# A change to a kernel

A Trainium2 kernel in raw Bass. Each change is traced through the code before it is run; then its result is given, and at the end why.

## The inputs

The reference program's inputs, by name, type and shape:

~~~text
L0_attn_x: float32 [8, 256, 128]
L0_attn_Wq: float32 [512, 128]
L0_attn_Wk: float32 [512, 128]
L0_attn_Wv: float32 [1024, 128]
L0_attn_Wg: float32 [1024, 128]
L0_attn_Wo: float32 [128, 1024]
L0_attn_gn_weight: float32 [1024]
L0_attn_gn_bias: float32 [1024]
L0_ffn_ln1_g: float32 [128]
L0_ffn_ln1_b: float32 [128]
L0_ffn_w_qkv: float32 [128, 384]
L0_ffn_b_qkv: float32 [384]
L0_ffn_w_o: float32 [128, 128]
L0_ffn_b_o: float32 [128]
L0_ffn_ln2_g: float32 [128]
L0_ffn_ln2_b: float32 [128]
L0_ffn_gate_w: float32 [128, 8]
L0_ffn_gate_b: float32 [8]
L0_ffn_W1: float32 [8, 128, 512]
L0_ffn_b1: float32 [8, 512]
L0_ffn_W2: float32 [8, 512, 128]
L0_ffn_b2: float32 [8, 128]
~~~

## The kernel

This version passes the check below. Parts that the changes do not touch are left out, as marked.

~~~python
from contextlib import ExitStack
import numpy as np
import concourse.bass as bass
from concourse import mybir
F32 = mybir.dt.float32
F32R = mybir.dt.float32r
U32 = mybir.dt.uint32
ALU = mybir.AluOpType
ACT = mybir.ActivationFunctionType
AX = mybir.AxisListType
P = 128
SEQ = 256
D = 128
# ... lines 14 to 20 left out
E, FT = 8, 4
HR, DR = 8, 64
# ... lines 23 to 89 left out
def build(nc, a, out):
# ... lines 91 to 96 left out
    with ctx:
# ... lines 98 to 131 left out
        sel = picked.enter_context(nc.sbuf_tensor("sel", [P, 2, 2, GA, P], F32R))
# ... lines 133 to 150 left out
        before = sb("before", [1, E, E])
# ... lines 152 to 189 left out
        ou = sb("ou", [P, 2, SEQ])
        bvb = ou[:, 0, 0:P]
        rec = sb("rec", [P, 2, 2, 4])
        o_tm = sb("o_tm", [P, CT, D])
        oT = sb("oT", [P, CH])
        x1 = sb("x1", [P, CT, D])
        st2 = sb("st2", [P, CT, 6])
        mv2 = sb("mv2", [P, CT, 2])
        r2 = sb("r2", [P, CT])
        h2n = oT
        lg = sb("lg", [P, CT, E])
        top = sb("top", [P, CT, 8])
        tix = sb("tix", [P, CT, 8], U32)
        tif = sb("tif", [P, CT, 2])
        dv = sb("dv", [P, CT])
        ev = sb("ev", [P, CT])
        den = sb("den", [P, 2, CT])
        ffn_only.close()
        scope[0] = ctx
        oh = sb("oh", [P, 2, 2, P])
        on = sb("on", [P, 2, SEQ])
        sg1 = sb("sg1", [P, HR, SEQ])
        zh = sb("zh", [P, SEQ], F32R)
        zl = sb("zl", [P, SEQ], F32R)
        th = sb("th", [P, 2, 2 * SEQ])
        qkr = [sb("qr", [P, 2, 4, SEQ]), sb("kr", [P, 2, 4, SEQ])]
        swap = sb("swap", [P, 2, 4, SEQ])
        sgT = [sb("sg0", [P, HR, SEQ]), sg1]
        ps = ctx.enter_context(nc.psum_tensor("ps", [P, 8, 512], F32))
        xs_d = nc.dram_tensor("xs", [XPAGES * P, DW], U32, kind="Internal").ap()
        os_d = nc.dram_tensor("os", [4 * NTOK + XPAGES * P, D], F32, kind="Internal").ap()
        ld = {k: ctx.enter_context(nc.semaphore("ld_" + k)) for k in ("x0", "x", "w", "late", "moe", "rwin", "r", "blank")}
        zeroed = sg("zeroed", 0)
        rw_high = sg("rw_high", 0)
        rw_low = sg("rw_low", 0)
        bob = sg("bob", 0)
        picks = sg("picks", 7)
        f = {k: sg("f_" + k, v) for k, v in dict(
            stat=8, rstd=1, xn=4, z=4, xnb=1, hTp=1, hT=1, qkp=2, hi=2, low=2, spread=8, strip_q=4, strip_k=4, vps=1, vaug=1,
            s_ps=16, smax=16, mTp=8, qm=8, st_ps=16, pexp=16, pv=8, ou=8, oqp=8, rec=8, o_tm=8, oTp=1, oT=1,
            x1p=1, x1=1, stat2=8, rstd2=1, z2=5, h2Tp=1, h2n=1, lgp=1, lg=1, top=4, tix=4, dv=2, ev=1, gw=4, one=2, taken=1, cum=4,
            half=1, x1c=4, x_done=4, chain=6, chain2=1).items()}
        m = {k: sg("m_" + k, v) for k, v in dict(
            start=4, rankp=1, pick=1, lim=1, slotf=1, sidx=1, table=16, eid=1, page=1,
            xTp=TILES, xT=TILES, ws=TILES, zps=TILES, hid=FT * TILES, outp=TILES, osb=TILES).items()}
        scattered = [sg("scattered%d" % i, 16 * 2 * CT) for i in range(2)]
        xl = [sg("xl%d" % i, 0) for i in range(8)]
        xo = [sg("xo%d" % i, 0) for i in range(8)]
        gathered = [sg("gat%d" % i, 16) for i in range(8)]
        r = {k: sg("r_" + k, v) for k, v in dict(
            stat=8, rstd=1, z=4, chain_z=1).items()}
        r.update({k: sg("r_" + k, v) for k, v in dict(
            zTp=1, zT=1, zh=1, zl=1, qkp=4, qk=4, swap_q=64, swap_k=64, swap_sin=4, cos=4, rot=4, vp=4, vr=4, gp=4, th=4, sgT=4, scp=8, sc=8, op=8, ost=16, omv=16,
            chain=8, ors=8, shift=8, oh=16, ohTp=8, on=8, yT=8, wop=1, x_done=1).items()})
        swapped = r["swap_q"], r["swap_k"]
        stored = ctx.enter_context(nc.semaphore("stored"))
        passed = ctx.enter_context(nc.semaphore("passed"))
        x_flat = x_sb[:].rearrange("p n d -> p (n d)")
        x_tok = x_d.rearrange("b (t p) d -> p (b t) d", p=P)
        out_tok = out.rearrange("b (t p) d -> p (b t) d", p=P)
        c_iota, c_page = route[:, 0:E], route[:, E:2 * E]
        c_thr = route[0:1, 2 * E:2 * E + E * TT].rearrange("p (e i) -> p e i", i=TT)
        c_below = route[0:1, 2 * E + E * TT:2 * E + E * TT + E * E].rearrange("p (e k) -> p e k", k=E)
        c_tile = route[0:1, 2 * E + E * TT + E * E:]
        NLD_W, NLD_LATE, NLD_MOE, NLD_R = 6, 5, 2, 5
        block = ctx.enter_context(nc.Block())
        def run_ffn(e, eng, rnd):
            n0 = rnd * NCH
            if rnd == 0:
                eng.pre(e, 0)
            eng.head(e, n0)
            for n in range(n0, n0 + NCH):
                eng.steps(e, n)
        def opens(n):
            return n % NCH == 0
        def closes(n):
            return n % NCH == NCH - 1
        def following(n, s):
            if s < 7:
                return n, s + 1
            return None if closes(n) else (n + 1, 0)
        def preceding(n, s):
# ... lines 272 to 277 stand in the diff
            start_ret(e, ret)
            run_ret(e, ret)
            run_ffn(e, ffn, 1)
            moe.experts(e, 1)
        def x_part(c, t):
            return x_flat[:, (c * CT + t) * D:(c * CT + t + 1) * D]
        def score_banks(u):
            return slice(0, 2) if u % 2 == 0 else slice(6, 8)
        HT, Q, K, V = 0, 2, 4, 7
        CHAIN = dict(merged=1, attended=3, rows2=4, halved=5, head2=5, logits=6, route=7)
        CLOSING = dict(merged=1, attended=2, rows2=3, halved=7, head2=4, logits=5, route=6)
        def chain(n):
            return CLOSING if closes(n) else CHAIN
        def ranked(n, s):
            return {(2, 6): n - 2, (3, 0): n - 2, (3, 7): n - 1}.get((n % NCH, s))
        RANKED_AT = 64
        def rank_bank(n):
            return ps[:, 5, RANKED_AT:RANKED_AT + (CT + 1) * E]
        AT = {piece: t for t, piece in enumerate(("out_t", "merged", "attended", "rows2", "head2", "logits", "route", "ranks", "table"))}
        SPREAD = {3: ((0, 0), (0, 1)), 4: ((0, 2), (0, 3)), 5: ((1, 0), (1, 1)), 6: ((1, 2), (1, 3))}
        FIRST_SPREAD = tuple((k, g) for g in range(GA) for k in range(2))
        FIRST_BANK = {HT: 0, Q: 6, K: 7, V: 1}
        def extra_bank(e_n, slot, first):
            return FIRST_BANK[slot] if first else 5
        def first_spread_bank(i):
            return (2, 3, 5)[i % 3]
        PROJ, OUT = 13, (13, 14)
        SIN, ADD = (15, 16, 17, 18), (19, 20, 21, 22)
        SILU = (23, 24, 25, 26)
        PLAN = (((0,), (1,)), ((2,), (3,)), ((4,), (5,)), ((SILU[0], 6), (SIN[0], SILU[1])),
                ((7, SIN[1]), (OUT[0], SIN[2])), ((8, SILU[2], SIN[3]), (OUT[1], ADD[0])),
                ((SILU[3], 9, ADD[1]), (10, ADD[2])), ((11, ADD[3]), (12,)))
        FIRST = (*range(7), SILU[0], 7, SILU[1], 8, SILU[2], 9, SILU[3], 10, 11, 12, *SIN, *ADD)
        LAG = 4
        def start_ret(e, eng):
            for p in FIRST:
                eng.piece(e, 0, 0, 0, p)
        def run_ret(e, eng):
            for c in range(NCH):
                eng.steps(e, c, range(2 * HR + (LAG if c == NCH - 1 else 0)), c > 0, c < NCH - 1)
            for p in OUT:
                eng.piece(e, 2 * NCH - 1, NCH - 1, 1, p)
        def planned(e, eng, c, u, gap, before, after):
            for p in PLAN[u % HR][gap] if u < 2 * HR else ():
                half = u // HR
                if p not in OUT and (half == 0 or after):
                    eng.piece(e, 2 * c + 1 + half, c + half, 1 - half, p)
                if p in OUT and (half == 1 or before):
                    eng.piece(e, 2 * c - 1 + half, c - 1 + half, 1 - half, p)
        def on_way(u, before):
            return u < 2 * HR and (u >= 0 or before)
        def wait_earlier(e, sig, n, k):
            if sig(n, k) > 0:
                e.wait_ge(sig.sem, sig(n, k))
        def stage_of(t):
            return max(i for i in range(len(PAGES)) if PAGE0[i] <= t)
        def scatter_done(e, n):
            e.wait_ge(scattered[n % 2].sem, scattered[n % 2](n // 2 + 1, 0))
        class SpMoe:
            @staticmethod
            def load(e, rnd, t):
                k, i = rnd * TILES + t, stage_of(t)
                if t == PAGE0[i]:
                    for c in range(KNOWN[i - 1] if i else 0, KNOWN[i]):
                        scatter_done(e, rnd * NCH + c)
                    e.wait_ge(m["page"].sem, rnd * len(PAGES) + i + 1)
                if k >= 8:
                    e.wait_ge(m["xTp"].sem, k - 7)
                    e.wait_ge(xo[k % 8].sem, 16 * (k // 8))
                page = e.value_load(pidx[0:1, t:t + 1], min_val=0, max_val=XPAGES - 1)
                e.dma_start(xt[:, k % 8, :].bitcast(U32), xs_d[bass.ds(page * P, P), :]).then_inc(xl[k % 8].sem, 16)
            @staticmethod
            def experts(e, rnd):
                for t in range(TILES):
                    SpMoe.load(e, rnd, t)
            @staticmethod
# ... lines 354 to 416 left out
        class PoolFfn:
# ... lines 418 to 467 left out
            def steps(e, n):
# ... lines 469 to 488 left out
                if closes(n):
# ... lines 490 to 590 left out
        class DveFfn:
# ... lines 592 to 602 left out
            @staticmethod
            def pre(e, n):
                DveFfn.stats(e, n)
                DveFfn.rows(e, n)
            @staticmethod
            def low_part(e, n, k, first=False):
                e.wait_ge(f["hi"].sem, f["hi"](n, k + 1))
                e.scalar_tensor_tensor(low[:, k, :], ps[:, extra_bank(n, (Q, K)[k], first), :], vec[:, BQK + k:BQK + k + 1], hi[:, k, :].bitcast(F32),
                                       ALU.add, ALU.subtract).then_inc(f["low"].sem, 1)
            @staticmethod
            def weigh(e, n, s):
                bb, g = divmod(s, GA)
                e.wait_ge(f["oqp"].sem, f["oqp"](n, s + 1))
                o = ps[:, 4, SEQ:2 * SEQ].rearrange("p (q j k) -> p q j k", q=2, k=32)
                e.reciprocal(rec[:, s % 2, :, :], o[:, :, :, DK]).then_inc(f["rec"].sem, 1)
                e.wait_ge(f["rec"].sem, f["rec"](n, s + 1))
                e.tensor_tensor(o_tm[:, 2 * bb:2 * bb + 2, 32 * g:32 * g + 32].rearrange("p q (j k) -> p q j k", k=DK), o[:, :, :, 0:DK],
                                rec[:, s % 2, :, :].unsqueeze(3).broadcast_to([P, 2, 4, DK]), ALU.mult).then_inc(f["o_tm"].sem, 1)
            @staticmethod
            def biggest(e, n, s, pr):
                e.wait_ge(f["s_ps"].sem, f["s_ps"](n, 2 * s + pr + 1))
                e.tensor_reduce(msp[:, s % 2, :, 64 * pr + AUG:64 * pr + AUG + 33:32].rearrange("p q j -> p j q"),
                                ps[:, score_banks(2 * s + pr), :].rearrange("p j (q k) -> p j q k", q=2), AX.X, ALU.max, negate=True).then_inc(f["smax"].sem, 1)
            @staticmethod
            def attended(e, n):
                x1c = x1[:].rearrange("p t d -> p (t d)")
                bank = 4 if closes(n) else 5
                e.wait_ge(f["x1p"].sem, f["x1p"](n, 1))
                e.wait_ge(f["xnb"].sem, f["xnb"](n, 1))
                e.tensor_tensor(x1c, ps[:, bank, :], xn[:, n % 2, :, :].rearrange("p t d -> p (t d)"), ALU.add).then_inc(f["x1"].sem, 1)
            @staticmethod
            def stats2(e, n):
                e.wait_ge(f["x1"].sem, f["x1"](n, 1))
                norm_stats(e, n, lambda t: x1[:, t, :], st2, mv2, f["stat2"])
            @staticmethod
            def rows2(e, n):
                e.wait_ge(f["stat2"].sem, f["stat2"](n, 8))
                e.wait_ge(f["rstd2"].sem, f["rstd2"](n, 1))
                if n >= 2:
                    scatter_done(e, n - 2)
                for t in range(CT):
                    e.tensor_scalar(rows[:, n % 2, :, t, 0:D], x1[:, t, :].unsqueeze(1).broadcast_to([P, 2, D]), mv2[:, t, 0:1], r2[:, t:t + 1],
                                    ALU.subtract, ALU.mult).then_inc(f["z2"].sem, 1)
                if n == 0:
                    e.wait_ge(ld["late"], 16 * NLD_LATE)
                c = n % NCH
                e.tensor_copy(rows[:, n % 2, :, :, D:D + 1].bitcast(U32), tok[:, n // NCH, :, CT * c:CT * c + CT].unsqueeze(3)).then_inc(f["z2"].sem, 1)
            @staticmethod
            def halved(e, n):
                xc = x_flat[:, n % NCH * CH:(n % NCH + 1) * CH]
                e.scalar_tensor_tensor(xc, x1[:].rearrange("p t d -> p (t d)"), 0.5, xc, ALU.mult, ALU.add).then_inc(f["half"].sem, 1)
            @staticmethod
            def head(e, n):
                if n == 0:
                    e.wait_ge(ld["w"], 16 * NLD_W)
                    e.wait_ge(zeroed.sem, 4)
                    e.tensor_copy(bvb[:], vec[:, BV:BV + 1].broadcast_to([P, P])).then_inc(bob.sem, 1)
                if n == 0:
                    e.wait_ge(ld["x"], 16)
                DveFfn.stats(e, n + 1)
                DveFfn.low_part(e, n, 0, True)
                DveFfn.low_part(e, n, 1, True)
                for i, (k, g) in enumerate(FIRST_SPREAD):
                    if k:
                        e.wait_ge(f["spread"].sem, f["spread"](n, i + 1))
                        e.tensor_scalar(kp[:, n % 2, g, :], ps[:, first_spread_bank(i), :], vec[:, BAUG + 1:BAUG + 2], None, ALU.add).then_inc(f["strip_k"].sem, 1)
                if n == 0:
                    e.wait_ge(bob.sem, 2)
                    e.tensor_tensor(bo_bc[:], bo_bc[:], ps[:, 4, 0:D], ALU.add).then_inc(bob.sem, 1)
                DveFfn.biggest(e, n, 0, 0)
                DveFfn.biggest(e, n, 0, 1)
                DveFfn.rows(e, n + 1)
            @staticmethod
            def steps(e, n):
                old = None if opens(n) else n - 1
                new = None if closes(n) else n + 1
# ... lines 679 to 690 stand in the diff
                        DveFfn.low_part(e, new, 0)
                    if s == K and new is not None:
                        DveFfn.low_part(e, new, 1)
                    if known is not None:
                        e.wait_ge(m["rankp"].sem, m["rankp"](known, 1))
                    if s == at["logits"] and old is not None:
                        DveFfn.logits(e, old)
                    if known is not None:
                        DveMoe.picked(e, known)
                        DveMoe.slots(e, known)
                    if s == 1 and n % NCH < NCH - 2:
                        DveFfn.stats(e, n + 2)
                    if s == 2 and n % NCH < NCH - 2:
                        DveFfn.rows(e, n + 2)
                    if s == at["attended"] and old is not None:
                        DveFfn.stats2(e, old)
                    if s == at["rows2"] and old is not None:
                        DveFfn.rows2(e, old)
                    if s == at["halved"] and old is not None:
                        DveFfn.halved(e, old)
                    if s == at["logits"] and old is not None:
                        DveFfn.choose(e, old)
                    if s == at["route"] and old is not None:
                        DveFfn.route(e, old)
                    if closes(n) and s == 1:
                        DveMoe.table(e, n // NCH, 0, 0)
                    if closes(n) and s == 4:
                        DveMoe.table(e, n // NCH, 0, 1)
                    if n == 0:
# ... lines 720 to 727 stand in the diff
                    DveFfn.weigh(e, n, 7)
                if t == AT["attended"]:
                    DveFfn.attended(e, n)
                    DveFfn.stats2(e, n)
                if t == AT["rows2"]:
                    DveFfn.rows2(e, n)
                if t == AT["merged"]:
                    DveMoe.table(e, n // NCH, 1, 0)
                if t == AT["head2"]:
                    DveMoe.table(e, n // NCH, 1, 1)
                if t == AT["logits"]:
                    DveFfn.logits(e, n)
                    DveFfn.choose(e, n)
                if t == AT["route"]:
                    DveFfn.route(e, n)
                if t == AT["ranks"]:
                    DveMoe.picked(e, n)
                    DveMoe.slots(e, n)
                if t == AT["table"]:
                    DveMoe.table(e, n // NCH, 2, 0)
                if t == AT["table"] + 1:
                    DveMoe.table(e, n // NCH, 2, 1)
                if t == AT["table"] + 2:
                    DveFfn.halved(e, n)
            @staticmethod
            def split_low(e, s):
                e.wait_ge(rw_high.sem, s + 1)
                e.tensor_tensor(rwl[:, 2 * s:2 * s + 2, :], rw_in[:, 2 * s:2 * s + 2, :], rwh[:, 2 * s:2 * s + 2, :].bitcast(F32), ALU.subtract).then_inc(rw_low.sem, 1)
            @staticmethod
            def logits(e, n):
                if n == 0:
                    e.wait_ge(ld["late"], 16 * NLD_LATE)
                e.wait_ge(f["lgp"].sem, f["lgp"](n, 1))
                e.tensor_tensor(lg[:], ps[:, 4 if closes(n) else 5, 0:CT * E].rearrange("p (t x) -> p t x", x=E), gb_bc[:].unsqueeze(1).broadcast_to([P, CT, E]), ALU.add).then_inc(f["lg"].sem, 1)
            @staticmethod
            def choose(e, n):
                e.wait_ge(f["lg"].sem, f["lg"](n, 1))
                e.sem_inc(passed)
                for t in range(CT):
                    e.max(top[:, t, :], lg[:, t, :]).then_inc(f["top"].sem, 1)
                e.wait_ge(f["top"].sem, f["top"](n, 4))
                e.tensor_tensor(dv[:], top[:, :, 1], top[:, :, 0], ALU.subtract).then_inc(f["dv"].sem, 1)
                for t in range(CT):
                    e.max_index(tix[:, t, :], top[:, t, :], lg[:, t, :]).then_inc(f["tix"].sem, 1)
                e.wait_ge(f["tix"].sem, f["tix"](n, 4))
                e.tensor_copy(tif[:], tix[:, :, 0:2]).then_inc(f["dv"].sem, 1)
            @staticmethod
            def route(e, n):
                c = n % NCH
                mine = slice(CT * c, CT * c + CT)
                if n == 0:
                    for dst in (cum[:, 0, :], over[:, :, TT], nxt[:]):
                        e.tensor_copy(dst, c_page[0:dst.shape[0], :]).then_inc(m["start"].sem, 1)
                    e.memset(shift[:], 0.0).then_inc(m["start"].sem, 1)
                    e.wait_ge(m["start"].sem, 4)
                e.wait_ge(f["dv"].sem, f["dv"](n, 2))
                for i in range(2):
                    e.tensor_tensor(oh8[:, i, :, :], c_iota.unsqueeze(1).broadcast_to([P, CT, E]), tif[:, :, i:i + 1].broadcast_to([P, CT, E]),
                                    ALU.is_equal).then_inc(f["one"].sem, 1)
                e.wait_ge(f["one"].sem, f["one"](n, 2))
                e.tensor_tensor(taken[:], oh8[:, 0, :, :], oh8[:, 1, :, :], ALU.add).then_inc(f["taken"].sem, 1)
                e.wait_ge(f["taken"].sem, f["taken"](n, 1))
                for t in range(CT):
                    if t or c:
                        e.wait_ge(f["cum"].sem, f["cum"](n, t))
                    e.tensor_tensor(cum[:, CT * c + t + 1, :], cum[:, CT * c + t, :], taken[:, t, :], ALU.add).then_inc(f["cum"].sem, 1)
        expert = {}
        class DveMoe:
            @staticmethod
            def picked(e, n):
                e.wait_ge(m["rankp"].sem, m["rankp"](n, 1))
                src = rank_bank(n)
                e.tensor_tensor(pick[:], oh8[:], src[:, 0:CT * E].rearrange("p (t x) -> p t x", x=E).unsqueeze(1).broadcast_to([P, 2, CT, E]),
                                ALU.mult).then_inc(m["pick"].sem, 1)
                e.tensor_copy(lim[:], src[0:1, CT * E:]).then_inc(m["lim"].sem, 1)
            @staticmethod
# ... lines 804 to 809 left out
            def table(e, rnd, i, part):
# ... lines 811 to 814 left out
                def known(k):
                    e.wait_ge(sig.sem, sig(G, k))
                if part == 0:
                    if G:
                        known(0)
# ... lines 820 to 822 left out
                    known(1)
                    e.tensor_reduce(last_page[:], over[:], AX.X, ALU.add).then_inc(sig.sem, 1)
                    known(2)
                    e.tensor_tensor(fresh[:], last_page[:], nxt[:], ALU.subtract).then_inc(sig.sem, 1)
                    known(3)
                    e.tensor_tensor(before[:], fresh[:].unsqueeze(1).broadcast_to([1, E, E]), c_below, ALU.mult).then_inc(sig.sem, 1)
                    known(4)
                    e.tensor_reduce(first[:], before[:], AX.X, ALU.add).then_inc(sig.sem, 1)
                    return
                known(5)
# ... lines 833 to 835 left out
                known(6)
                e.tensor_reduce(eidf[:, 0:NP], past[:, 0:NP, :], AX.X, ALU.add).then_inc(sig.sem, 1)
                known(7)
                e.tensor_tensor(step[:], shift[:, 1:], shift[:, 0:E], ALU.subtract).then_inc(sig.sem, 1)
                known(8)
                e.tensor_scalar(eidx[:, mine], eidf[:, 0:NP], 1.0, -1.0, ALU.mult, ALU.add).then_inc(m["eid"].sem, 1)
                known(9)
                e.tensor_tensor(moved[:, 0:NP, :], past[:, 0:NP, :], step[:].unsqueeze(1).broadcast_to([1, NP, E]), ALU.mult).then_inc(sig.sem, 1)
                known(10)
                e.tensor_reduce(pagef[:, 0:NP], moved[:, 0:NP, :], AX.X, ALU.add).then_inc(sig.sem, 1)
                known(11)
# ... lines 847 to 849 left out
                else:
                    e.tensor_scalar(used[:], first[:], -1.0, float(NP), ALU.mult, ALU.add).then_inc(sig.sem, 1)
                    known(12)
                    e.tensor_scalar(used[:], used[:], 0.0, None, ALU.max).then_inc(sig.sem, 1)
                    known(13)
                    e.tensor_tensor(used[:], used[:], fresh[:], ALU.min).then_inc(sig.sem, 1)
                    known(14)
# ... lines 857 to 888 left out
            def experts(e, rnd):
                n = rnd * NCH + NCH - 1
                for t in range(TILES + 1):
# ... lines 892 to 895 left out
                    DveFfn.last_chunk(e, n, t)
# ... lines 897 to 906 left out
        class DveRet:
# ... lines 908 to 948 left out
            def steps(e, c, steps, before, after):
# ... lines 950 to 967 left out
                for u in steps:
# ... lines 969 to 982 left out
                    if u == 2 and not after:
                        e.wait_ge(r["x_done"].sem, CB)
                        DveFfn.stats(e, NCH)
                    if u == 5 and not after:
                        DveFfn.rows(e, NCH)
        @block.vector
        def _(e):
            e.wait_ge(ld["x0"], 16)
            run(e, DveFfn, DveMoe, DveRet)
        class ActFfn:
# ... lines 993 to 1014 left out
            def evac_out(e, n, s):
                e.wait_ge(f["pv"].sem, f["pv"](n, s + 1))
                wait_earlier(e, f["oqp"], n, s - 1)
                e.activation(ou[:, s % 2, :], ps[:, 4, 0:SEQ], ACT.Identity).then_inc(f["ou"].sem, 1)
# ... lines 1019 to 1047 left out
            def steps(e, n):
                old = None if opens(n) else n - 1
                new = None if closes(n) else n + 1
# ... lines 1051 to 1055 left out
                for s in range(8):
                    behind = preceding(n, s)
# ... lines 1058 to 1074 left out
                    if behind:
                        ActFfn.evac_out(e, *behind)
# ... lines 1077 to 1159 left out
                    if on_way(u - 3, before):
                        affine(u - 3)
                    planned(e, ActRet, c, u, 1, before, after)
        @block.scalar
        def _(e):
            e.wait_ge(zeroed.sem, 1)
            e.activation(ev[:], mhalf[:], ACT.Exp)
            run(e, ActFfn, ActMoe, ActRet)
        def transposes(e, dst, src, sig):
            for t in range(CT):
                last = e.transpose(dst(t), src(t), ident[:])
            last.then_inc(sig.sem, 1)
        class PeFfn:
            @staticmethod
            def pre(e, n):
                pass
            @staticmethod
            def head_t(e, n, first=False):
                e.wait_ge(f["z"].sem, f["z"](n, 4))
                transposes(e, lambda t: ps[:, extra_bank(n, HT, first), t * P:(t + 1) * P], lambda t: z[:, t, :], f["hTp"])
            @staticmethod
            def query_key(e, n, k, first=False):
                e.matmul(ps[:, extra_bank(n, (Q, K)[k], first), :], wqk[:, k, :], hT[:], start=True, stop=True).then_inc(f["qkp"].sem, 1)
            @staticmethod
            def value_rows(e, n, first=False):
                for t in range(CT):
                    last = e.matmul(ps[:, extra_bank(n, V, first), t * D:(t + 1) * D], hT[:, t * P:(t + 1) * P], wv[:], start=True, stop=True)
                last.then_inc(f["vps"].sem, 1)
            @staticmethod
            def spread(e, n, k, g, bank):
                for part, src in enumerate((hi, low)):
                    last = e.matmul(ps[:, bank, :], sel[:, k, part, g, :], src[:, k, :], start=(part == 0), stop=(part == 1))
                last.then_inc(f["spread"].sem, 1)
            @staticmethod
            def maxima_t(e, n, s):
                e.wait_ge(f["smax"].sem, f["smax"](n, 2 * s + 2))
                for q in range(2):
                    last = e.transpose(ps[:, 5, q * P:(q + 1) * P], msp[:, s % 2, q, :], ident[:])
                last.then_inc(f["mTp"].sem, 1)
            @staticmethod
            def scores(e, n, s):
                bb, g = divmod(s, GA)
                lo = bb * SEQ
                if opens(n) and s == 0:
                    e.wait_ge(f["vaug"].sem, f["vaug"](n, 1))
                    e.wait_ge(f["strip_q"].sem, f["strip_q"](n, GA))
                    e.wait_ge(f["strip_k"].sem, f["strip_k"](n, GA))
                wait_earlier(e, f["smax"], n, 2 * s)
                for q in range(2):
                    for u in range(2):
                        for jj in range(2):
                            j = 32 * (2 * u + jj)
                            last = e.matmul(ps[:, 6 * u + jj, q * SEQ:(q + 1) * SEQ], qp[j:j + 32, n % 2, g, lo + q * P:lo + (q + 1) * P],
                                            kp[j:j + 32, n % 2, g, lo:lo + SEQ], start=True, stop=True)
                        if q:
                            last.then_inc(f["s_ps"].sem, 1)
            @staticmethod
            def scores_t(e, n, s, pr):
                bb, g = divmod(s, GA)
                lo = bb * SEQ
                u = 2 * s + pr
                wait_earlier(e, f["pexp"], n, u)
                if pr == 0:
                    e.wait_ge(f["qm"].sem, f["qm"](n, s + 1))
                for q in range(2):
                    for jj in range(2):
                        j = 32 * (2 * pr + jj)
                        last = e.matmul(ps[:, 2 + jj, q * SEQ:(q + 1) * SEQ], kp[j:j + 32, n % 2, g, lo + q * P:lo + (q + 1) * P],
                                        qm[j:j + 32, s % 2, :], start=True, stop=True)
                last.then_inc(f["st_ps"].sem, 1)
            @staticmethod
            def values(e, n, s):
                bb, g = divmod(s, GA)
                e.wait_ge(f["pexp"].sem, f["pexp"](n, 2 * s + 2))
                if n == 0 and s == 0:
                    e.wait_ge(bob.sem, 3)
# ... lines 1236 to 1242 stand in the diff
                        last = e.matmul(ps[32 * j:32 * j + 32, 4, 0:SEQ], vaug[:, n % 2, at:at + 32], pt[:, (2 * s + j // 2) % 4, j % 2, k * SEQ:(k + 1) * SEQ],
                                        start=(k == 0), stop=(k == 1), tile_position=(0, 32 * j))
                last.then_inc(f["pv"].sem, 1)
# ... lines 1246 to 1251 stand in the diff
            @staticmethod
            def merged(e, n):
                e.wait_ge(f["o_tm"].sem, f["o_tm"](n, 8))
                transposes(e, lambda t: ps[:, 5, t * P:(t + 1) * P], lambda t: o_tm[:, t, :], f["oTp"])
            @staticmethod
            def attended(e, n, bank):
                e.wait_ge(f["oT"].sem, f["oT"](n, 1))
                for t in range(CT):
                    last = e.matmul(ps[:, bank, t * D:(t + 1) * D], oT[:, t * P:(t + 1) * P], wo[:], start=True, stop=True)
                last.then_inc(f["x1p"].sem, 1)
            @staticmethod
            def head2_t(e, n):
                e.wait_ge(f["z2"].sem, f["z2"](n, 5))
                transposes(e, lambda t: ps[:, 5, t * P:(t + 1) * P], lambda t: rows[:, n % 2, 0, t, 0:D], f["h2Tp"])
            @staticmethod
            def logits(e, n, bank):
                if n == 0:
                    e.wait_ge(ld["late"], 16 * NLD_LATE)
                e.wait_ge(f["h2n"].sem, f["h2n"](n, 1))
                for t in range(CT):
                    last = e.matmul(ps[:, bank, t * E:(t + 1) * E], h2n[:, t * P:(t + 1) * P], gate_w[:], start=True, stop=True)
                last.then_inc(f["lgp"].sem, 1)
            @staticmethod
            def head(e, n):
                if n == 0:
                    e.wait_ge(ld["w"], 16 * NLD_W)
                PeFfn.head_t(e, n, True)
                if n == 0:
                    e.wait_ge(bob.sem, 1)
                    e.wait_ge(zeroed.sem, 4)
                    e.matmul(ps[:, 4, 0:D], bvb[:], wo[:], start=True, stop=True).then_inc(bob.sem, 1)
                e.wait_ge(f["hT"].sem, f["hT"](n, 1))
                PeFfn.query_key(e, n, 0, True)
                PeFfn.query_key(e, n, 1, True)
                PeFfn.value_rows(e, n, True)
                e.wait_ge(picks.sem, picks(n // NCH, 7))
                e.wait_ge(f["low"].sem, f["low"](n, 2))
                for i, (k, g) in enumerate(FIRST_SPREAD):
                    if i >= 3:
                        before_k, before_g = FIRST_SPREAD[i - 3]
                        evacuated = (f["strip_q"], f["strip_k"])[before_k]
                        e.wait_ge(evacuated.sem, evacuated(n, before_g + 1))
                    PeFfn.spread(e, n, k, g, first_spread_bank(i))
                PeFfn.scores(e, n, 0)
            @staticmethod
            def extra(e, n, s):
                old = None if opens(n) else n - 1
                new = None if closes(n) else n + 1
                at, known = chain(n), ranked(n, s)
                if s == HT and new is not None:
                    PeFfn.head_t(e, new)
                if s == Q and new is not None:
                    e.wait_ge(f["hT"].sem, f["hT"](new, 1))
                    PeFfn.query_key(e, new, 0)
                if s == K and new is not None:
                    PeFfn.query_key(e, new, 1)
                if s == V and new is not None:
                    PeFfn.value_rows(e, new)
                if s == at["merged"] and old is not None:
                    PeFfn.merged(e, old)
                if s == at["attended"] and old is not None:
                    PeFfn.attended(e, old, 5)
                if s == at["head2"] and old is not None:
                    PeFfn.head2_t(e, old)
                if s == at["logits"] and old is not None:
                    PeFfn.logits(e, old, 5)
                if known is not None:
                    PeMoe.ranks(e, known)
            @staticmethod
            def extra_done(e, n, s):
                old = None if opens(n) else n - 1
                new = None if closes(n) else n + 1
                at, known = chain(n), ranked(n, s)
                if s == HT and new is not None:
                    e.wait_ge(f["hT"].sem, f["hT"](new, 1))
                if s == Q and new is not None:
                    e.wait_ge(f["low"].sem, f["low"](new, 1))
                if s == K and new is not None:
                    e.wait_ge(f["low"].sem, f["low"](new, 2))
                if s == V and new is not None:
                    e.wait_ge(f["vaug"].sem, f["vaug"](new, 1))
                if s == at["merged"] and old is not None:
                    e.wait_ge(f["oT"].sem, f["oT"](old, 1))
                if s == at["attended"] and old is not None:
                    e.wait_ge(f["x1"].sem, f["x1"](old, 1))
                if s == at["head2"] and old is not None:
                    e.wait_ge(f["h2n"].sem, f["h2n"](old, 1))
                if s == at["logits"] and old is not None:
                    e.wait_ge(f["lg"].sem, f["lg"](old, 1))
                if known is not None:
                    e.wait_ge(m["pick"].sem, m["pick"](known, 1))
                    e.wait_ge(m["lim"].sem, m["lim"](known, 1))
            @staticmethod
            def steps(e, n):
                new = None if closes(n) else n + 1
                for s in range(8):
                    ahead, behind = following(n, s), preceding(n, s)
                    PeFfn.maxima_t(e, n, s)
                    if new is not None and s - 1 in SPREAD:
                        k, g = SPREAD[s - 1][1]
                        evacuated = (f["strip_q"], f["strip_k"])[k]
# ... lines 1353 to 1358 stand in the diff
                        PeFfn.values(e, *behind)
                    PeFfn.scores_t(e, n, s, 1)
                    if new is not None and s in SPREAD:
                        e.wait_ge(f["smax"].sem, f["smax"](ahead[0], 2 * ahead[1] + 1))
# ... lines 1363 to 1370 stand in the diff
                if t == AT["out_t"]:
                    PeFfn.out_t(e, n, 7)
                if t == AT["merged"]:
                    PeFfn.merged(e, n)
                if t == AT["attended"]:
                    PeFfn.attended(e, n, 4)
                if t == AT["head2"]:
                    PeFfn.head2_t(e, n)
                if t == AT["logits"]:
                    PeFfn.logits(e, n, 4)
                if t == AT["ranks"]:
                    PeMoe.ranks(e, n)
        class PeMoe:
            @staticmethod
            def ranks(e, n):
                dst, c = rank_bank(n), n % NCH
                e.wait_ge(f["cum"].sem, f["cum"](n, 4))
                e.matmul(dst, sums[:, 1, :], cum[:, CT * c:CT * c + CT + 1, :].rearrange("p t x -> p (t x)"), start=True, stop=False)
                e.matmul(dst[:, 0:CT * E], sums[:, 0, :], taken[:].rearrange("p t x -> p (t x)"), start=False, stop=True).then_inc(m["rankp"].sem, 1)
            @staticmethod
            def turned(e, rnd, t):
                k = rnd * TILES + t
                e.wait_ge(xl[k % 8].sem, 16 * (k // 8 + 1))
                if t >= 2:
                    e.wait_ge(m["xT"].sem, k - 1)
                e.transpose(ps[:, 6 + t % 2, 0:P], xt[:, k % 8, 0:D], ident[:]).then_inc(m["xTp"].sem, 1)
            @staticmethod
            def hidden(e, rnd, t):
                k = rnd * TILES + t
                e.wait_ge(m["xT"].sem, k + 1)
                e.wait_ge(m["ws"].sem, k + 1)
                for i in range(FT):
                    last = e.matmul(ps[:, t % 2, i * P:(i + 1) * P], ws[:, k % 4, i * P:(i + 1) * P], hTe[:, t % 2, :], start=True, stop=True)
                last.then_inc(m["zps"].sem, 1)
            @staticmethod
            def out(e, rnd, t):
                k, s = rnd * TILES + t, stage_of(t)
                if t == 0:
                    e.wait_ge(ld["moe"], 16 * NLD_MOE * (rnd + 1))
                if t == PAGE0[s]:
                    e.wait_ge(m["eid"].sem, rnd * len(PAGES) + s + 1)
                x = e.value_load(eidx[0:1, t:t + 1], min_val=0, max_val=E - 1)
                e.wait_ge(m["hid"].sem, FT * (k + 1))
                if t >= 2:
                    e.wait_ge(m["osb"].sem, k - 1)
                for i in range(FT):
                    last = e.matmul(ps[:, 2 + t % 2, 0:D], hid[:, t % 2, i, :],
                                    wpack[:, bass.ds(x, 1), WW2 + i * D:WW2 + (i + 1) * D].rearrange("p o w -> p (o w)"), start=(i == 0), stop=(i == FT - 1))
                last.then_inc(m["outp"].sem, 1)
            @staticmethod
            def experts(e, rnd):
                n = rnd * NCH + NCH - 1
                PeMoe.turned(e, rnd, 0)
                for t in range(TILES + 1):
                    if t + 1 < TILES:
                        PeMoe.turned(e, rnd, t + 1)
                    if t < TILES:
                        PeMoe.hidden(e, rnd, t)
                    if t == 0:
                        PeFfn.values(e, n, 7)
                    if t:
                        PeMoe.out(e, rnd, t - 1)
                    PeFfn.last_chunk(e, n, t)
        class PeRet:
            @staticmethod
            def released(e, s, p):
                if p <= 4:
                    e.wait_ge(r["qk"].sem, r["qk"](s, p))
                elif p <= 8:
                    e.wait_ge(r["sgT"].sem, r["sgT"](s, p - 4))
                else:
                    e.wait_ge(r["vr"].sem, r["vr"](s, p - 8))
            @staticmethod
            def piece(e, s, c, bb, p):
                if p in OUT:
# ... lines 1446 to 1448 left out
                    for h in range(HR):
                        last = e.matmul(ps[:, 5, t * D:(t + 1) * D], yT[:, bb, h, t * P:(t + 1) * P], rwo[:, h, :], start=(h == 0), stop=(h == HR - 1))
                    if t == 1:
                        last.then_inc(r["wop"].sem, 1)
# ... lines 1453 to 1460 left out
                if p == 0:
# ... lines 1462 to 1465 left out
                    for t in range(2):
                        last = e.transpose(ps[:, 5, t * P:(t + 1) * P], z[:, 2 * bb + t, :], ident[:])
                    last.then_inc(r["zTp"].sem, 1)
                elif p <= 4:
                    if p == 1:
                        e.wait_ge(r["zT"].sem, r["zT"](s, 1))
                    for k in range(2):
                        last = e.matmul(bank[:, k * SEQ:(k + 1) * SEQ], rw[:, 2 * (p - 1) + k, :], zT[:], start=True, stop=True)
                    last.then_inc(r["qkp"].sem, 1)
                elif p <= 8:
# ... lines 1476 to 1479 left out
                    for k in range(2):
                        for i, (w, x) in enumerate(((rwh, zh), (rwl, zh), (rwh, zl))):
                            last = e.matmul(bank[:, k * SEQ:(k + 1) * SEQ], w[:, 8 + 2 * (p - 5) + k, :], x[:], start=(i == 0), stop=(i == 2))
                    last.then_inc(r["gp"].sem, 1)
                else:
                    t, half = divmod(p - 9, 2)
                    for i, (w, x) in enumerate(((rwh, zh), (rwl, zh), (rwh, zl))):
                        last = e.matmul(bank, x[:, t * P:(t + 1) * P], w[:, 4 * half:4 * half + 4, :].rearrange("p k o -> p (k o)"),
                                        start=(i == 0), stop=(i == 2))
                    last.then_inc(r["vp"].sem, 1)
            @staticmethod
            def steps(e, c, steps, before, after):
                def scores(u):
# ... lines 1493 to 1496 left out
                    for lo, hi_, at in ((0, SEQ, 0), (P, SEQ, SEQ)):
                        for k in range(2):
                            j = DR * k
                            last = e.matmul(ps[:, k, at:at + hi_ - lo], qkr[1][j:j + DR, bb, hp, lo:lo + P], qkr[0][j:j + DR, bb, hp, lo:hi_], start=True, stop=True)
                            if at:
                                last.then_inc(r["scp"].sem, 1)
# ... lines 1503 to 1514 left out
                def normed_t(u):
                    e.wait_ge(r["oh"].sem, r["oh"](2 * c, 2 * u + 2))
                    wait_earlier(e, r["on"], 2 * c, u)
                    for q in range(2):
                        last = e.transpose(ps[:, 4, q * P:(q + 1) * P], oh[:, u % 2, q, :], ident[:])
                    last.then_inc(r["ohTp"].sem, 1)
# ... lines 1521 to 1530 left out
        def _(e):
            run(e, PeFfn, PeMoe, PeRet)
# ... lines 1533 to 1545 left out
~~~

## The check

Each version is built for the chip and then run in the instruction-level simulator with its race detector on. The run must end, and the outputs must be finite and agree with the reference within bounds. A version can fail by a data race, a semaphore race, a deadlock, NaN or inf, wrong values, a read of memory that it has not written, or a refusal by the build. The simulator fills memory that was never written with NaN and refuses most reads of bytes that still belong to an earlier tile.

## Change 1, to the kernel above

~~~diff
--- before.py
+++ after.py
@@ -272,6 +272,11 @@
             if s:
                 return n, s - 1
             return None if opens(n) else (n - 1, 7)
+        def two_back(n, s):
+            last = preceding(n, s) if s != 1 else None
+            return preceding(*last) if last else None
+        def settled(n, s):
+            return preceding(n, s) if s == 0 or (closes(n) and s == 7) else None
         def run(e, ffn, moe, ret):
             run_ffn(e, ffn, 0)
             moe.experts(e, 0)
@@ -679,12 +684,14 @@
                 at = chain(n)
                 for s in range(8):
                     bb, g = divmod(s, GA)
-                    ahead, behind, known = following(n, s), preceding(n, s), ranked(n, s)
+                    ahead, known = following(n, s), ranked(n, s)
                     e.wait_ge(f["mTp"].sem, f["mTp"](n, s + 1))
                     e.tensor_tensor(qm[:, s % 2, :], ps[:, 5, 0:SEQ], qp[:, n % 2, g, bb * SEQ:(bb + 1) * SEQ].bitcast(F32), ALU.add).then_inc(f["qm"].sem, 1)
                     if ahead:
                         DveFfn.biggest(e, *ahead, 0)
                         DveFfn.biggest(e, *ahead, 1)
+                    if two_back(n, s):
+                        DveFfn.weigh(e, *two_back(n, s))
                     if s == at["attended"] and old is not None:
                         DveFfn.attended(e, old)
                     if s == Q and new is not None:
@@ -720,8 +727,8 @@
                         DveFfn.split_low(e, s)
                     if closes(n) and s >= 5:
                         DveMoe.stage(e, n // NCH, s - 5)
-                    if behind:
-                        DveFfn.weigh(e, *behind)
+                    if settled(n, s):
+                        DveFfn.weigh(e, *settled(n, s))
             @staticmethod
             def last_chunk(e, n, t):
                 if t == AT["out_t"]:
@@ -1236,7 +1243,7 @@
                     e.wait_ge(zeroed.sem, 4)
                 if opens(n) and n and s == 0:
                     e.wait_ge(r["on"].sem, r["on"](2 * NCH, 0))
-                wait_earlier(e, f["o_tm"], n, s)
+                wait_earlier(e, f["ou"], n, s)
                 for k in range(2):
                     for j in range(4):
                         at = ((2 * bb + k) * HA + 4 * g + j) * VW
@@ -1246,6 +1253,7 @@
             @staticmethod
             def out_t(e, n, s):
                 e.wait_ge(f["ou"].sem, f["ou"](n, s + 1))
+                wait_earlier(e, f["o_tm"], n, s)
                 for q in range(2):
                     last = e.transpose(ps[:, 4, SEQ + q * P:SEQ + (q + 1) * P], ou[:, s % 2, q * P:(q + 1) * P], ident[:])
                 last.then_inc(f["oqp"].sem, 1)
@@ -1353,6 +1361,8 @@
                         e.wait_ge(evacuated.sem, evacuated(new, g + 1))
                     if ahead:
                         PeFfn.scores(e, *ahead)
+                    if two_back(n, s):
+                        PeFfn.out_t(e, *two_back(n, s))
                     PeFfn.scores_t(e, n, s, 0)
                     PeFfn.extra(e, n, s)
                     if behind:
@@ -1363,8 +1373,8 @@
                         for i, (k, g) in enumerate(SPREAD[s]):
                             e.wait_ge(f["low"].sem, f["low"](new, k + 1))
                             PeFfn.spread(e, new, k, g, i)
-                    if behind:
-                        PeFfn.out_t(e, *behind)
+                    if settled(n, s):
+                        PeFfn.out_t(e, *settled(n, s))
                     PeFfn.extra_done(e, n, s)
             @staticmethod
             def last_chunk(e, n, t):
~~~

### Trace

1. The diff, in order:
   - Helpers: `two_back(n, s)` gives two steps earlier, and None at s=1. `settled(n, s)` gives one step earlier, at s=0 or at a closing s=7.
   - DVE `steps`: `behind` goes. `weigh(*two_back)` comes after both `biggest` calls. It reads PSUM bank 4 columns 256:512, writes `rec` and `o_tm`, and increments `rec` and `o_tm`.
   - DVE step end: `weigh(*behind)` becomes `weigh(*settled)`.
   - PE `values`: `wait_earlier` moves from `o_tm` to `ou`. It writes bank 4 columns 0:256.
   - PE `out_t`: it gains `wait_earlier(e, f["o_tm"], n, s)` and writes bank 4 columns 256:512.
   - PE `steps`: `out_t(*two_back)` comes after `scores(ahead)`. At the step end, `out_t(*behind)` becomes `out_t(*settled)`.

2. Is every group handled once and in order?
   - In an opening chunk, s=0 gives None for both helpers and s=1 gives None. Then s=2 gives group 0, s=3 gives 1, and so on to s=7 giving 5.
   - In the next chunk, s=0 gives `two_back`=(n-1,6) and then `settled`=(n-1,7), and s=1 gives None. A closing chunk at s=7 gives 5 by `two_back` and 6 by `settled`; `last_chunk` gives 7.
   - The sequence 0..7 is complete on both engines, so the counts `oqp`=8 and `o_tm`=8 per chunk hold. At a closing s=0, `settled` still yields (n-1,7), as needed.
   - `behind` has no remaining use in DVE `steps`.

3. Can PE and DVE deadlock?
   - PE step s=4 runs maxima_t(4), scores(5), then out_t(2). That `out_t` waits for `ou` count 3 (evac of group 2, ACT step 3) and `o_tm` count 2 (weigh(1), DVE step 3).
   - DVE step 3 reaches weigh(1) after biggest(4), whose scores PE issued in its own step 3 before out_t(1).
   - DVE step 4 does biggest(5) and then weigh(2). PE issues scores(5) before out_t(2), so the orders match.
   - At s=0, out_t(n-1,7) waits for `o_tm` count 7, which is weigh(n-1,6). DVE runs that early in the same step, after out_t(n-1,6).
   - At a closing s=7, out_t(6) waits for `o_tm` count 6, which is weigh(5), also early in step 7.
   - PE merged(old) at s=1 waits for `o_tm` count 8, supplied by the settled weigh at the end of DVE step 0. No cycle appears.

4. Is `ou[:, s % 2, :]` overwritten early?
   - evac_out(s) has `wait_earlier(e, f["oqp"], n, s - 1)`. For s=4 that is `oqp` count 3, so out_t(2), the last reader of slot 0, is done. PE issued out_t(2) in step 4 and values(4) in step 5, so the increment comes.
   - The delayed `out_t` is therefore safe for this buffer.

5. Are the bytes of bank 4 protected?
   - Columns 0:256: values(3) waits for `ou` count 3, so evac_out(2) has read them.
   - Columns 256:512: out_t(3) waits for `o_tm` count 3, so weigh(2) has finished both reads.
   - At byte level each half has its own chain, and it closes.

6. Is `o_tm` safe between chunks?
   - merged(n-1) on PE at step 1 reads all of it. weigh(n,0) waits for out_t(n,0) at PE step 2. The Trainium skill's TensorE page says matmuls start and complete in program order, so merged's transposes are complete by then.
   - `rec[:, s % 2]` alternates. The reader of group s-2 stands earlier on the same in-order vector queue, and the wait for `rec` inside weigh(s-1), between the two, covers it.

7. Is the accumulation of `values` disturbed by `out_t` in the same bank?
   - Both are TensorE work in program order, and `values` runs k=0 and k=1 with no `out_t` between them. Bit clearing by the transposes falls outside any open group.

8. Is bank 4 as a whole protected? The old wait `wait_earlier(e, f["o_tm"], n, s)` made values(s) follow weigh(s-1), so no vector read of bank 4 could overlap. Middle trip, PE step 4:
   - out_t(2) writes columns 256:512 and raises `oqp` to 3.
   - scores_t(4,0) waits for `pexp` count 8 and `qm` count 5. DVE issues that `qm` at the start of its step 4, before weigh(2).
   - extra(4) has no logits, merged, attended or head2 at s=4. In CHAIN, rows2=4 is not a PE item. K=4 is query_key(new), which adds no wait. In CLOSING, head2=4 waits for `z2`, raised by rows2 at DVE step 3, before weigh(2) of step 4.
   - values(3) waits for `pexp` count 8 and `ou` count 3, both ACT increments.
   
   DVE meanwhile, once `oqp` is 3, runs the reciprocal on `ps[:, 4, SEQ:2 * SEQ]`, waits for `rec`, and runs the multiply, which reads the same bank. None of the printed waits before values(3) counts anything that DVE raises after weigh(2). PE thus writes bank 4, partitions 0..127, while DVE reads bank 4.

9. Could an unseen ACT dependency close it?
   - ACT's exp for group 3 feeds `pexp` count 8. Its inputs come from scores_t(3,*), issued in PE step 3, before out_t(2) exists. evac_out(2) likewise precedes out_t(2).
   - These increments cannot depend on weigh(2), since out_t(2) itself waits for that evac. The `pexp` lines are left out, but nothing printed makes them follow weigh(2).

10. Do disjoint columns excuse it?
   - The Trainium skill's PSUM page says a TensorE write and a VectorE read of one bank and quadrant at once is a collision even at disjoint columns, and that guarding must be by bank.
   - The kernel keeps that rule elsewhere. In DVE `steps`, `e.wait_ge(m["rankp"].sem, ...)` stands before `logits`, although ranks uses bank 5 from column 64 and logits uses 0:32. `picked` repeats the wait for the data itself.

11. Other trips:
   - At s=2, out_t(0) then values(1) runs against weigh(0).
   - At s=0, values(n-1,7) runs against weigh(n-1,6).
   - In `experts` at t=0, values(n,7) waits for `ou` count 7 while the settled weigh(6) may still read.
   - ACT's evac_out(3) can also read bank 4 beside weigh(2), for it waits only for `pv` and an `oqp` count.
   - Step 5 stands for bytes only.

12. Forecast: the order of groups, the slots and the progress of the queues hold. The missing order between `values` and the preceding `weigh` on bank 4 recurs in nearly every step, first at n=0, s=2. Numbers in a byte-accurate run would be right, so the race detector's bank conflict is expected to be met first.

Verdict before the run: it fails with a data race (chance of passing: 8 in 100).

### Result

The version failed with a data race.

~~~text
PsumBankConflict: PSUM bank conflict (core 0): PE WRITE(ps) and the earlier DVE READ(ps) both use PSUM bank 4, partitions 0-31, and nothing orders them: the earlier instruction is DVE instruction #54 and engine PE is only synchronized with DVE instructions through #51.
Prior Instruction I-3334 : DVE Reciprocal wait:S[f_oqp]>=1 out=[dt.float32@rec_set:[[16, 128], [1, 8]]] in=[dt.float32@ps_set+2312:[[4096, 128], [32, 8]]]  update:S[f_rec]++1
Current Instruction I-10698 :  PE Matmult wait:S[f_ou]>=1 out=[dt.float32@ps_set+2048:[[4096, 32], [1, 256]]] in=[dt.float32@pt_set+2048:[[4096, 128], [1, 256]], dt.float32@vaug_set+64:[[2080, 128], [1, 32]]] start_tensor_calc=True stop_tensor_calc=False tile_size=(128, 32) tile_position=(0, 0) 
~~~

## Trying a fix

Step 8 found this fault. The message's DVE Reciprocal (wait `f_oqp`>=1) is weigh(0) at n=0; its PE Matmult (wait `f_ou`>=1) is values(1). PE is synchronized with DVE only through #51, short of #54. `values` needs its `o_tm` wait back, which covers both weigh reads.

~~~diff
--- before.py
+++ after.py
@@ -1244,5 +1244,5 @@
                 if opens(n) and n and s == 0:
                     e.wait_ge(r["on"].sem, r["on"](2 * NCH, 0))
-                wait_earlier(e, f["ou"], n, s)
+                wait_earlier(e, f["o_tm"], n, s)
                 for k in range(2):
                     for j in range(4):
~~~

values(s) now follows weigh(s-1), and thereby out_t(s-1) and evac_out(s-1). evac_out(s) waits for `pv`, so the ACT read is ordered as well. The delayed `out_t` and `weigh` remain. The new risk is a deadlock, but DVE reaches weigh(s-1) after only `biggest`, whose scores PE issued earlier; the settled steps end before values(n,0) and values(n,7). Left-out ACT and Pool lines could still hide a dependency on the old placement. Chance of passing: 88 in 100.

The patched version passed the check.

The run confirms the restored order and shows no deadlock in the simulator; the patched version was not run on a chip. The patch cures the fault and gives up the overlap of `values(s)` with `weigh(s-1)`, while the delayed placement stays. "after only `biggest`" is false: the `mTp` wait and the `qm` add also come first, and for a settled group so does the rest of the DVE step. The `o_tm` wait in `out_t` is now redundant, since `values(s)` precedes it on PE.

## Why change 1 failed

The Trainium skill's PSUM page decides the case: a TensorE write and a VectorE read must be kept apart by bank and quadrant, and disjoint columns do not excuse them. Before the change the `o_tm` wait in `values` supplied that order. The page says such an overlap on trn2 raises `PSUM_COLLISION` and mostly gives the reader wrong data, so a run on a chip would be at fault if the two overlap in time (not run).

The trace in hindsight. The forecast of a data race was right. Step 8 decided it by following the waits before `values` past the `oqp` increment, and step 10 supplied the bank rule. Its words "guarding must be by bank" are too strict: the page asks for bank and quadrant, and gives the bank alone as the simple version; here `values` writes all four quadrants, so the two agree. Step 11 named the pair and step 12 its place, n=0, s=2. Step 9 reasons about exp lines that are left out; the message fits it. Its reason, that `out_t(2)` waits for the evacuation, covers only the `ou` increment, so "cannot" is too strong for `pexp`. Step 11's `experts` case also passes through left-out waits behind `hidden`, and the failing run does not test it. Its case of `evac_out(3)` beside `weigh(2)` is absent from the patched version: `values(3)` now waits for `o_tm` at 3, and `evac_out(3)` follows through `pv`. Step 12's remark on right numbers in a byte-accurate run stays untested.

To carry over. When a wait is moved or exchanged because two halves of a PSUM bank have separate byte-level chains, recheck every pair of engines on that bank and quadrant, since a TensorE write and a VectorE read conflict there even at disjoint columns.
